# A change to a kernel

A Trainium2 kernel in Tile for eight cores. Each change is traced through the code before it is run; then its result is given, and at the end why.

## The inputs

From the reference program:

~~~python
kernel_name = 'mk_seq_postln_d1_jaxref_r8_9f6494'
_drawn_inputs = setup_float32
def setup_float32(seed: int=0):
    np.random.seed(seed)
    _w = jnp.asarray
    def _L0_attn_setup():
        import jax, jax.numpy as jnp
        import numpy as np
        import math
        DIM = 128
        NUM_HEADS = 16
        HEAD_DIM = DIM // NUM_HEADS
        BATCH = 4
        SEQ = 512
        def _feature_map(x, R):
            x = x / math.sqrt(HEAD_DIM)
            proj = jnp.einsum('bhnd,dm->bhnm', x, R)
            sq_norm = jnp.sum(x * x, axis=-1, keepdims=True)
            return jnp.exp(proj - 0.5 * sq_norm)
        key = jax.random.key(0)
        ks = jax.random.split(key, 10)
        s = 1.0 / math.sqrt(DIM)
        return {'x': jax.random.normal(ks[0], (BATCH, SEQ, DIM), dtype=jnp.float32), 'Wq': jax.random.normal(ks[1], (DIM, DIM), dtype=jnp.float32) * s, 'bq': jax.random.normal(ks[2], (DIM,), dtype=jnp.float32) * 0.01, 'Wk': jax.random.normal(ks[3], (DIM, DIM), dtype=jnp.float32) * s, 'bk': jax.random.normal(ks[4], (DIM,), dtype=jnp.float32) * 0.01, 'Wv': jax.random.normal(ks[5], (DIM, DIM), dtype=jnp.float32) * s, 'bv': jax.random.normal(ks[6], (DIM,), dtype=jnp.float32) * 0.01, 'Wo': jax.random.normal(ks[7], (DIM, DIM), dtype=jnp.float32) * s, 'bo': jax.random.normal(ks[8], (DIM,), dtype=jnp.float32) * 0.01, 'R': jax.random.normal(ks[9], (HEAD_DIM, HEAD_DIM), dtype=jnp.float32) * 0.4}
    _L0_attn_in = _L0_attn_setup()
    def _L0_ffn_setup():
        import jax, jax.numpy as jnp
        import numpy as np
        E, H, I, K = (8, 128, 256, 2)
        B, S = (4, 256)
        key = jax.random.key(0)
        k1, k2, k3, k4 = jax.random.split(key, 4)
        x = jax.random.normal(k1, (B, S, H), dtype=jnp.float32)
        router_w = jax.random.uniform(k2, (E, H), dtype=jnp.float32, minval=-1.0, maxval=1.0) / np.sqrt(H).astype(np.float32)
        w13 = jax.random.normal(k3, (E, H, 2 * I), dtype=jnp.float32) * 0.02
        w2 = jax.random.normal(k4, (E, I, H), dtype=jnp.float32) * 0.02
        return {'x': x, 'router_w': router_w, 'w13': w13, 'w2': w2}
    _L0_ffn_in = _L0_ffn_setup()
    _d = {'L0_attn_x': _L0_attn_in['x'], 'L0_attn_Wq': _L0_attn_in['Wq'], 'L0_attn_bq': _L0_attn_in['bq'], 'L0_attn_Wk': _L0_attn_in['Wk'], 'L0_attn_bk': _L0_attn_in['bk'], 'L0_attn_Wv': _L0_attn_in['Wv'], 'L0_attn_bv': _L0_attn_in['bv'], 'L0_attn_Wo': _L0_attn_in['Wo'], 'L0_attn_bo': _L0_attn_in['bo'], 'L0_attn_R': _L0_attn_in['R'], 'L0_ffn_router_w': _L0_ffn_in['router_w'], 'L0_ffn_w13': _L0_ffn_in['w13'], 'L0_ffn_w2': _L0_ffn_in['w2']}
    _x0 = _d['L0_attn_x']
    _d['L0_attn_x'] = jax.random.normal(jax.random.fold_in(jax.random.key(0), 1), (32, 256, 128), dtype=_x0.dtype)
    del _x0
    return _d
def setup_float32(seed=0):
    import zlib
    import numpy as np
    out = dict(_drawn_inputs(seed))
    spreads = {}
    factors = {'L0_attn_bq': 8.0,
     'L0_attn_bk': 8.0,
     'L0_attn_bo': 8.0,
     'L0_ffn_router_w': 8.0,
     'L0_ffn_w13': 8.0,
     'L0_ffn_w2': 8.0}
    for name, (base, spread) in spreads.items():
        noise = np.random.default_rng([zlib.crc32(name.encode()), seed]).standard_normal(out[name].shape)
        drawn = base * np.exp(spread * noise) if base else spread * noise
        out[name] = jnp.asarray(drawn.astype(out[name].dtype))
    for name, factor in factors.items():
        out[name] = (out[name] * factor).astype(out[name].dtype)
    return out
def setup_inputs():
    return {k: jnp.asarray(v).astype(jnp.bfloat16) for k, v in setup_float32(0).items()}
~~~

## The kernel

This version passes the check below.

~~~python
import concourse.bass as bass
from concourse import mybir
from concourse.libnrt import (
    PhysicalAddress,
    get_dma_mask_from_physical,
    logical_to_physical_core_id,
)
F32 = mybir.dt.float32
BF16 = mybir.dt.bfloat16
F16 = mybir.dt.float16
ACT = mybir.ActivationFunctionType
ALU = mybir.AluOpType
AX = mybir.AxisListType
ET = mybir.EngineType
P = 128
NCORES = 8
E = 8
NB = 4
BT = 256
NH = 2
HT = 512
def input_shard_spec():
    return {"L0_attn_x": (("core_a", "core_b", "hbm"), None, None)}
class Sched:
    HOP = {"PE": 0.20, "ACT": 0.17, "DVE": 0.16, "POOL": 0.10, "SP": 1.9, "GD": 1.9, "OUT": 0.1}
    SELF = {"PE": 0.0, "ACT": 0.10, "DVE": 0.13, "POOL": 0.10, "SP": 1.9, "GD": 1.9, "OUT": 0.0}
    def __init__(self, slots):
        self.ops, self.T, self.ps, self.free = [], {}, {}, {t: [0.0] * n for t, n in slots.items()}
    def psum(self, key, pool, shape, dtype, tag, name):
        self.ps[key] = (pool, shape, dtype, tag, name)
    def op(self, eng, cost, fn, r=(), w=(), prio=0.0, lat=None):
        self.ops.append((eng, cost, fn, tuple(r), tuple(w), prio, lat))
    def run(self):
        ops = self.ops
        n = len(ops)
        deps = [set() for _ in range(n)]
        lw, rd, touch = {}, {}, {}
        for i, (eng, cost, fn, r, w, prio, lat) in enumerate(ops):
            for k in r:
                if k in lw:
                    deps[i].add(lw[k])
            for k in w:
                if k in lw:
                    deps[i].add(lw[k])
                deps[i] |= rd.get(k, set())
            for k in r:
                rd.setdefault(k, set()).add(i)
            for k in w:
                lw[k], rd[k] = i, set()
            for k in set(r) | set(w):
                if k in self.ps:
                    touch.setdefault(k, []).append(i)
            deps[i].discard(i)
        left = {k: len(v) for k, v in touch.items()}
        slot_of = {}
        done, fin = set(), {}
        efree = {}
        pend = list(range(n))
        while pend:
            cands = []
            for i in pend:
                if not deps[i] <= done:
                    continue
                eng, cost, fn, r, w, prio, lat = ops[i]
                t = efree.get(eng, 0.0)
                for d in deps[i]:
                    de, dl = ops[d][0], ops[d][6]
                    t = max(t, fin[d] + (dl if dl is not None else (self.SELF[eng] if de == eng else self.HOP[de])))
                ok = True
                for k in set(r) | set(w):
                    if k in self.ps and k not in slot_of:
                        fl = self.free[self.ps[k][3]]
                        if not fl:
                            ok = False
                        else:
                            t = max(t, min(fl))
                if ok:
                    cands.append((t, prio, i))
            assert cands, "no op can run"
            tmin = min(c[0] for c in cands)
            e0 = ops[min(cands)[2]][0]
            best = min(
                (c for c in cands if ops[c[2]][0] == e0 and c[0] <= tmin + 0.06), key=lambda c: (c[1], c[0], c[2])
            )
            t, prio, i = best
            eng, cost, fn, r, w, prio, lat = ops[i]
            for k in set(r) | set(w):
                if k in self.ps:
                    if k not in slot_of:
                        pool, shape, dtype, tag, name = self.ps[k]
                        fl = self.free[tag]
                        fl.remove(min(fl))
                        slot_of[k] = tag
                        self.T[k] = pool.tile(shape, dtype, name=name, tag=tag)
            fn()
            fin[i] = t + cost
            efree[eng] = t + cost
            done.add(i)
            pend.remove(i)
            for k in set(r) | set(w):
                if k in self.ps:
                    left[k] -= 1
                    if left[k] == 0:
                        self.free[slot_of[k]].append(fin[i] + self.HOP[eng])
        return max(fin.values())
def kernel(tc, ins, outs):
    nc = tc.nc
    groups = [list(range(NCORES))]
    with (
        tc.sbuf_pool(name="const", bufs=1) as const,
        tc.tile_pool(name="dram", bufs=NB, space=bass.MemoryType.DRAM) as dram,
        tc.psum_pool(name="psa", bufs=3) as psa,
        tc.psum_pool(name="psm", bufs=3) as psm,
        tc.psum_pool(name="psy", bufs=2) as psy,
    ):
        gath = const.tile([P, NCORES, 8, P], BF16, name="gath")
        with tc.collective(replica_groups=groups, shared_outs=[gath[:]], sems=NB) as cc:
            body(tc, nc, ins, outs[0], const, dram, psa, psm, psy, gath, cc)
def body(tc, nc, ins, out, const, dram, psa, psm, psy, gath, cc):
    x = ins["L0_attn_x"]
    S = Sched({"at": 3, "mm": 3, "py": 2})
    op, T = S.op, S.T
    pools = {"at": psa, "mm": psm, "py": psy}
    cnt = [0]
    def sb(shape, dtype, name):
        cnt[0] += 1
        return const.tile(shape, dtype, name="%s_%d" % (name, cnt[0]))
    def ps(key, shape, dtype, tag, name):
        S.psum(key, pools[tag], shape, dtype, tag, name)
    def mm(o, l, r, start, stop):
        nc.tensor.matmul(o, lhsT=l, rhs=r, start=start, stop=stop, skip_group_check=True)
    def flat(ap):
        return ap.rearrange("p t n -> p (t n)")
    ob = sb([P, 8, P], BF16, "ob")
    xt = sb([P, NB, 2, P], BF16, "xt")
    wraw = sb([P, 4, P], BF16, "wraw")
    rsb = sb([P, 8], BF16, "rsb")
    bqk = sb([P, 2], BF16, "bqk")
    brow = sb([1, 2, 4, P], BF16, "brow")
    rwraw = sb([E, P], BF16, "rwraw")
    w13 = sb([P, E, 512], BF16, "w13")
    w2 = sb([P, E, 2, P], BF16, "w2")
    ones = sb([P, HT], BF16, "ones")
    ident = sb([P, P], BF16, "ident")
    mask = sb([P, 16, 8], F16, "mask")
    mhalf = sb([P, 4], F32, "mhalf")
    eps = sb([P, 2], F32, "eps")
    id16 = sb([P, P], F16, "id16")
    idc = sb([P, P], BF16, "idc")
    negm = sb([P, P], F16, "negm")
    rblk = sb([P, P], F16, "rblk")
    rs = sb([P, 8], F32, "rs")
    bq32 = sb([P, 1], F32, "bq32")
    wT = sb([P, 3, P], BF16, "wT")
    woc = sb([P, P], F16, "woc")
    boc = sb([1, P], F16, "boc")
    nmean = sb([P, 2], F32, "nmean")
    rwT = sb([P, E], BF16, "rwT")
    xT = sb([P, NH, 4, P], BF16, "xT")
    qp = sb([P, NH, HT], BF16, "qp")
    kvb = sb([P, NB, P], F16, "kvb")
    x1T = sb([P, NH, 4, P], F16, "x1T")
    wbc = sb([P, NH, E, HT], F16, "wbc")
    maskf = mask[:].rearrange("p a b -> p (a b)")
    def load(key, o, i, pr, cost=0.36, lat=1.7):
        op("SP", cost, lambda: nc.sync.dma_start(out=o, in_=i), w=[key], prio=pr, lat=lat)
    def gload(key, o, i, pr):
        op("POOL", 0.5, lambda: nc.gpsimd.dma_start(out=o, in_=i), w=[key], prio=pr, lat=1.9)
    def xin(h):
        return xt[:, 2 * h : 2 * h + 2], x[2 * h : 2 * h + 2].rearrange("b (p j) d -> p b j d", j=2)
    load("xt0", *xin(0), 0)
    for i, k in enumerate(["Wk", "Wq"]):
        load("wraw%d" % i, wraw[:, i, :], ins["L0_attn_" + k][:, :], 1 + i)
    load("xt1", *xin(1), 3)
    for i, k in enumerate(["Wv", "Wo"]):
        load("wraw%d" % (i + 2), wraw[:, i + 2, :], ins["L0_attn_" + k][:, :], 4 + i)
    for e in range(0, E, 2):
        load("w13%d" % (e // 2), w13[:, e : e + 2], ins["L0_ffn_w13"][e : e + 2].rearrange("e h i -> h e i"), 10 + e, 0.8)
    for e in range(0, E, 4):
        load("w2%d" % (e // 4), w2[:, e : e + 4], ins["L0_ffn_w2"][e : e + 4].rearrange("e (b p) h -> p e b h", p=P), 20 + e, 1.5)
    op("POOL", 0.2, lambda: nc.gpsimd.memset(ones[:], 1.0), w=["ones"], prio=-9)
    op("POOL", 0.24, lambda: nc.gpsimd.affine_select(
        out=ident[:], in_=ones[:, 0:P], pattern=[[-1, P]], base=0, channel_multiplier=1,
        compare_op=ALU.is_equal, fill=0.0), r=["ones"], w=["ident"], prio=-8)
    op("POOL", 0.05, lambda: (nc.gpsimd.memset(eps[:, 0:1], 1e-8), nc.gpsimd.memset(eps[:, 1:2], 1e-5)), w=["eps"], prio=-8)
    gload("bk", bqk[:, 0:1], ins["L0_attn_bk"][:].unsqueeze(1), -7)
    gload("rsb", rsb[:], ins["L0_attn_R"][:, :].partition_broadcast(16), -6)
    op("POOL", 0.35, lambda: nc.gpsimd.affine_select(
        out=mask[:], in_=ones[:, 0:P].rearrange("p (a b) -> p a b", b=8), pattern=[[-8, 16], [0, 8]],
        base=0, channel_multiplier=1, compare_op=ALU.is_ge, fill=0.0), r=["ones"], w=["mask"], prio=-5)
    op("POOL", 0.35, lambda: nc.gpsimd.affine_select(
        out=mask[:], in_=mask[:], pattern=[[8, 16], [0, 8]],
        base=7, channel_multiplier=-1, compare_op=ALU.is_ge, fill=0.0), r=["mask"], w=["mask"], prio=-4.5)
    gload("bq", bqk[:, 1:2], ins["L0_attn_bq"][:].unsqueeze(1), -5.5)
    for i, k in enumerate(["bv", "bo"]):
        gload(k, brow[0:1, i], ins["L0_attn_" + k][:].partition_broadcast(4).unsqueeze(0), -3 + i)
    gload("rw", rwraw[:], ins["L0_ffn_router_w"][:, :], -1)
    op("POOL", 0.05, lambda: nc.gpsimd.memset(mhalf[:], -0.5), w=["mhalf"], prio=-0.5)
    op("ACT", 1.28, lambda: nc.scalar.preload_act_table_set("natural_log_exp_and_others"), w=["tab"], prio=-9)
    op("DVE", 0.1, lambda: nc.vector.tensor_copy(id16[:], ident[:]), r=["ident"], w=["id16"], prio=9)
    op("DVE", 0.1, lambda: nc.vector.tensor_scalar(out=idc[:], in0=ident[:], scalar1=-1.0 / P, scalar2=None, op0=ALU.add),
       r=["ident"], w=["idc"], prio=9)
    op("DVE", 0.1, lambda: nc.vector.tensor_scalar(
        out=negm[:], in0=maskf, scalar1=-0.0625, scalar2=None, op0=ALU.mult), r=["mask"], w=["negm"], prio=8)
    op("DVE", 0.07, lambda: nc.vector.tensor_scalar(
        out=rs[:], in0=rsb[:], scalar1=float(8.0 ** -0.5), scalar2=None, op0=ALU.mult), r=["rsb"], w=["rs"], prio=8)
    op("DVE", 0.2, lambda: nc.vector.tensor_tensor(
        out=rblk[:].rearrange("p (a b) -> p a b", b=8), in0=mask[:],
        in1=rs[:].unsqueeze(1).to_broadcast([P, 16, 8]), op=ALU.mult), r=["rs", "mask"], w=["rblk"], prio=8)
    op("DVE", 0.07, lambda: nc.vector.tensor_copy(bq32[:], bqk[:, 1:2]), r=["bq"], w=["bq32"], prio=8)
    def wtr(i, eng, pr):
        k = "psw%d" % i
        ps(k, [P, P], BF16, "mm", "psw")
        op("PE", 0.07, lambda: nc.tensor.transpose(T[k][:], wraw[:, i, :], ident[:]), r=["wraw%d" % i, "ident"], w=[k], prio=pr)
        if i < 3 and eng == "ACT":
            op("ACT", 0.16, lambda: nc.scalar.activation(out=wT[:, i, :], in_=T[k][:], func=ACT.Copy), r=[k], w=["wT%d" % i], prio=pr)
        elif i < 3:
            op("DVE", 0.13, lambda: nc.vector.tensor_copy(wT[:, i, :], T[k][:]), r=[k], w=["wT%d" % i], prio=pr)
        else:
            op("DVE", 0.2, lambda: nc.vector.tensor_reduce(out=nmean[:, 0:1], in_=T[k][:], op=ALU.add, axis=AX.X), r=[k], w=["nm0"], prio=pr)
            op("DVE", 0.07, lambda: nc.vector.tensor_scalar(out=nmean[:, 0:1], in0=nmean[:, 0:1], scalar1=-1.0 / P, scalar2=None, op0=ALU.mult),
               r=["nm0"], w=["nm0"], prio=pr)
            op("DVE", 0.2, lambda: nc.vector.tensor_scalar(out=woc[:], in0=T[k][:], scalar1=nmean[:, 0:1], scalar2=None, op0=ALU.add),
               r=[k, "nm0"], w=["woc"], prio=pr)
    wtr(0, "ACT", 10)
    wtr(1, "ACT", 10.1)
    wtr(2, "ACT", 22)
    wtr(3, "DVE", 60)
    op("DVE", 0.2, lambda: nc.vector.tensor_reduce(out=nmean[0:1, 1:2], in_=brow[0:1, 1, 0], op=ALU.add, axis=AX.X), r=["bo"], w=["nm1"], prio=60)
    op("DVE", 0.07, lambda: nc.vector.tensor_scalar(out=nmean[0:1, 1:2], in0=nmean[0:1, 1:2], scalar1=-1.0 / P, scalar2=None, op0=ALU.mult),
       r=["nm1"], w=["nm1"], prio=60)
    op("DVE", 0.1, lambda: nc.vector.tensor_scalar(out=boc[:], in0=brow[0:1, 1, 0], scalar1=nmean[0:1, 1:2], scalar2=None, op0=ALU.add),
       r=["nm1", "bo"], w=["boc"], prio=60)
    def attn(h):
        pr = 2.0 * h
        tg = "at" if h == 0 else "mm"
        K = lambda s: "%s%d" % (s, h)
        xTf = flat(xT[:, h])
        b0 = 2 * h
        ps(K("px"), [P, 4, P], BF16, "at", "px")
        def f():
            for t in range(4):
                nc.tensor.transpose(T[K("px")][:, t, :], xt[:, b0 + t // 2, t % 2, :], ident[:])
        op("PE", 0.3, f, r=[K("xt"), "ident"], w=[K("px")], prio=pr)
        op("DVE", 0.33, lambda: nc.vector.tensor_copy(xT[:, h], T[K("px")][:]), r=[K("px")], w=[K("xT")], prio=pr)
        hat = sb([P, 2, HT], F16, "hat")
        sq = sb([P, 2, HT], F16, "sq")
        ps(K("pk"), [P, HT], F32, tg, "pk")
        op("PE", 0.3, lambda: mm(T[K("pk")][:], wT[:, 0, :], xTf, True, True), r=["wT0", K("xT")], w=[K("pk")], prio=11 + pr)
        op("ACT", 0.57, lambda: nc.scalar.activation(out=hat[:, 0], in_=T[K("pk")][:], func=ACT.Identity, bias=bqk[:, 0:1]),
           r=[K("pk"), "bk"], w=[K("hk")], prio=11 + pr)
        op("DVE", 0.335, lambda: nc.vector.tensor_tensor(out=sq[:, 0], in0=hat[:, 0], in1=hat[:, 0], op=ALU.mult), r=[K("hk")], w=[K("sk")], prio=11 + pr)
        ps(K("pq"), [P, HT], F32, tg, "pq")
        op("PE", 0.3, lambda: mm(T[K("pq")][:], wT[:, 1, :], xTf, True, True), r=["wT1", K("xT")], w=[K("pq")], prio=12 + pr)
        op("DVE", 0.66, lambda: nc.vector.tensor_scalar(out=hat[:, 1], in0=T[K("pq")][:], scalar1=bq32[:, 0:1], scalar2=None, op0=ALU.add),
           r=[K("pq"), "bq32"], w=[K("hq")], prio=12 + pr)
        op("DVE", 0.335, lambda: nc.vector.tensor_tensor(out=sq[:, 1], in0=hat[:, 1], in1=hat[:, 1], op=ALU.mult), r=[K("hq")], w=[K("sq")], prio=13 + pr)
        v = sb([P, 4, P], F16, "v")
        ps(K("pv"), [P, 4, P], F32, tg, "pv")
        op("PE", 0.25, lambda: mm(flat(T[K("pv")][:]), ones[0:1, 0:P], flat(brow[0:1, 0]), True, False), r=["ones", "bv"], w=[K("pv")], prio=21 + pr)
        def f():
            for t in range(4):
                mm(T[K("pv")][:, t], xT[:, h, t], wT[:, 2, :], False, t == 3)
        op("PE", 0.27, f, r=["wT2", K("xT")], w=[K("pv")], prio=22 + pr)
        op("DVE", 0.6, lambda: nc.vector.tensor_copy(v[:], T[K("pv")][:]), r=[K("pv")], w=[K("v")], prio=22 + pr)
        kp = sb([P, 4, P], F16, "kp")
        ps(K("pka"), [P, 4, P], F32, tg, "pka")
        def f():
            for t in range(4):
                mm(T[K("pka")][:, t], hat[:, 0, t * P : (t + 1) * P], rblk[:], t == 0, False)
        op("PE", 0.27, f, r=[K("hk"), "rblk"], w=[K("pka")], prio=30 + pr)
        def f():
            for t in range(4):
                mm(T[K("pka")][:, t], sq[:, 0, t * P : (t + 1) * P], negm[:], False, t == 3)
        op("PE", 0.27, f, r=[K("sk"), "negm"], w=[K("pka")], prio=30 + pr)
        op("ACT", 0.48, lambda: nc.scalar.activation(out=kp[:], in_=T[K("pka")][:], func=ACT.Exp), r=[K("pka"), "tab"], w=[K("kp")], prio=30 + pr)
        ps(K("pqa"), [P, HT], F32, tg, "pqa")
        op("PE", 0.25, lambda: mm(T[K("pqa")][:], rblk[:], hat[:, 1], True, False), r=[K("hq"), "rblk"], w=[K("pqa")], prio=31 + pr)
        op("PE", 0.25, lambda: mm(T[K("pqa")][:], negm[:], sq[:, 1], False, True), r=[K("sq"), "negm"], w=[K("pqa")], prio=31 + pr)
        op("ACT", 0.48, lambda: nc.scalar.activation(out=qp[:, h], in_=T[K("pqa")][:], func=ACT.Exp), r=[K("pqa"), "tab"], w=[K("qp")], prio=31 + pr)
        ps(K("pkv"), [P, 2, P], F32, tg, "pkv")
        def f():
            for t in range(4):
                mm(T[K("pkv")][:, t // 2], kp[:, t], v[:, t], t == 0, t == 3)
        op("PE", 0.27, f, r=[K("kp"), K("v")], w=[K("pkv")], prio=40 + pr)
        op("DVE", 0.335, lambda: nc.vector.tensor_tensor(
            out=kvb[:, b0 : b0 + 2], in0=T[K("pkv")][:], in1=maskf.unsqueeze(1).to_broadcast([P, 2, P]), op=ALU.mult),
           r=[K("pkv"), "mask"], w=[K("kvb")], prio=40 + pr)
        lz = sb([P, HT], F32, "lz")
        zb = sb([P, HT], F32, "zb")
        ps(K("pz"), [P, HT], F32, tg, "pz")
        op("PE", 0.25, lambda: mm(T[K("pz")][:], maskf, qp[:, h], True, True), r=[K("qp"), "mask"], w=[K("pz")], prio=41 + pr)
        op("ACT", 0.57, lambda: nc.scalar.activation(out=lz[:], in_=T[K("pz")][:], func=ACT.Ln, bias=eps[:, 0:1]),
           r=[K("pz"), "tab", "eps"], w=[K("lz")], prio=41 + pr)
        op("ACT", 0.45, lambda: nc.scalar.activation(out=zb[:], in_=lz[:], func=ACT.Exp, scale=-1.0), r=[K("lz"), "tab"], w=[K("zb")], prio=41 + pr)
        onT = sb([P, HT], F16, "onT")
        ps(K("po"), [P, 2, BT], F32, "at", "po")
        def f():
            for j in range(2):
                mm(T[K("po")][:, j], kvb[:, b0 + j], qp[:, h, j * BT : (j + 1) * BT], j == 0, j == 1)
        op("PE", 0.27, f, r=[K("kvb"), K("qp")], w=[K("po")], prio=50 + pr)
        op("DVE", 0.6, lambda: nc.vector.tensor_tensor(out=onT[:], in0=flat(T[K("po")][:]), in1=zb[:], op=ALU.mult), r=[K("po"), K("zb")], w=[K("onT")], prio=50 + pr)
        ps(K("pr"), [P, HT], F32, "at", "pr")
        def f():
            mm(T[K("pr")][:], boc[0:1, :], ones[0:1, :], True, False)
            mm(T[K("pr")][:], idc[:], xTf, False, False)
        op("PE", 0.5, f, r=["boc", "ones", "idc", K("xT")], w=[K("pr")], prio=60 + pr)
        op("PE", 0.25, lambda: mm(T[K("pr")][:], woc[:], onT[:], False, True), r=["woc", K("onT")], w=[K("pr")], prio=60 + pr)
        rsq = sb([P, HT], BF16, "rsq")
        op("ACT", 0.48, lambda: nc.scalar.activation(out=rsq[:], in_=T[K("pr")][:], func=ACT.Square, scale=float(P ** -0.5)), r=[K("pr")], w=[K("rsq")], prio=61 + pr)
        ps(K("pss"), [P, HT], F32, "at", "pss")
        op("PE", 0.25, lambda: mm(T[K("pss")][:], ones[:, 0:P], rsq[:], True, True), r=[K("rsq"), "ones"], w=[K("pss")], prio=61 + pr)
        lv = sb([P, HT], F32, "lv")
        rstd = sb([P, HT], F32, "rstdb")
        op("ACT", 0.57, lambda: nc.scalar.activation(out=lv[:], in_=T[K("pss")][:], func=ACT.Ln, bias=eps[:, 1:2]), r=[K("pss"), "tab", "eps"], w=[K("lv")], prio=62 + pr)
        op("ACT", 0.45, lambda: nc.scalar.activation(out=rstd[:], in_=lv[:], func=ACT.Exp, scale=-0.5), r=[K("lv"), "tab"], w=[K("rstd")], prio=62 + pr)
        op("DVE", 0.6, lambda: nc.vector.tensor_tensor(out=flat(x1T[:, h]), in0=T[K("pr")][:], in1=rstd[:], op=ALU.mult), r=[K("pr"), K("rstd")], w=[K("x1T")], prio=62 + pr)
        if h == 0:
            ps("prw", [P, E], BF16, "mm", "prw")
            op("PE", 0.05, lambda: nc.tensor.transpose(T["prw"][:], rwraw[:], ident[0:E, 0:E]), r=["rw", "ident"], w=["prw"], prio=59)
            op("DVE", 0.07, lambda: nc.vector.tensor_copy(rwT[:], T["prw"][:]), r=["prw"], w=["rwT"], prio=59)
        ps(K("pl"), [P, 4, E], F32, "at", "pl")
        def f():
            for t in range(4):
                mm(T[K("pl")][:, t], x1T[:, h, t], rwT[:], t == 0, t == 3)
        op("PE", 0.12, f, r=[K("x1T"), "rwT"], w=[K("pl")], prio=70 + pr)
        s48 = [P, 4, E]
        rp = 70 + pr
        lg, m8, sh, pe, sel, pm, gate = (sb(s48, F32 if nm != "gate" else F16, nm) for nm in ("lg", "m8", "sh", "pe", "sel", "pm", "gate"))
        ws, zs = sb([P, 4], F32, "ws"), sb([P, 4], F32, "zs")
        op("DVE", 0.1, lambda: nc.vector.tensor_copy(lg[:], T[K("pl")][:]), r=[K("pl")], w=[K("lg")], prio=rp)
        def f():
            for t in range(4):
                nc.vector.max(m8[:, t], lg[:, t])
        op("DVE", 0.31, f, r=[K("lg")], w=[K("m8")], prio=rp)
        op("DVE", 0.1, lambda: nc.vector.tensor_tensor(out=sh[:], in0=lg[:], in1=m8[:, :, 0:1].to_broadcast(s48), op=ALU.subtract), r=[K("m8"), K("lg")], w=[K("sh")], prio=rp)
        if h == 0:
            op("ACT", 0.12, lambda: nc.scalar.activation(out=pe[:], in_=sh[:], func=ACT.Exp), r=[K("sh"), "tab"], w=[K("pe")], prio=rp)
        else:
            th, den = sb(s48, F32, "th"), sb(s48, F32, "den")
            op("ACT", 0.12, lambda: nc.scalar.activation(out=th[:], in_=sh[:], func=ACT.Tanh, scale=0.5), r=[K("sh"), "tab2"], w=[K("th")], prio=rp)
            op("DVE", 0.1, lambda: nc.vector.tensor_scalar(out=den[:], in0=th[:], scalar1=-1.0, scalar2=1.0, op0=ALU.mult, op1=ALU.add), r=[K("th")], w=[K("den")], prio=rp)
            op("DVE", 0.27, lambda: nc.vector.reciprocal(den[:], den[:]), r=[K("den")], w=[K("den")], prio=rp)
            op("DVE", 0.1, lambda: nc.vector.scalar_tensor_tensor(out=pe[:], in0=th[:], scalar=1.0, in1=den[:], op0=ALU.add, op1=ALU.mult), r=[K("den"), K("th")], w=[K("pe")], prio=rp)
        op("DVE", 0.1, lambda: nc.vector.tensor_tensor(out=sel[:], in0=lg[:], in1=m8[:, :, 1:2].to_broadcast(s48), op=ALU.is_ge), r=[K("m8"), K("lg")], w=[K("sel")], prio=rp + 0.1)
        op("DVE", 0.1, lambda: nc.vector.tensor_tensor(out=pm[:], in0=pe[:], in1=sel[:], op=ALU.mult), r=[K("pe"), K("sel")], w=[K("pm")], prio=rp)
        op("DVE", 0.1, lambda: nc.vector.tensor_reduce(out=zs[:], in_=pe[:], op=ALU.add, axis=AX.X), r=[K("pe")], w=[K("zs")], prio=rp)
        op("DVE", 0.1, lambda: nc.vector.tensor_reduce(out=ws[:], in_=pm[:], op=ALU.add, axis=AX.X), r=[K("pm")], w=[K("ws")], prio=rp)
        op("DVE", 0.07, lambda: nc.vector.scalar_tensor_tensor(out=ws[:], in0=zs[:], scalar=1e-6, in1=ws[:], op0=ALU.mult, op1=ALU.add), r=[K("ws"), K("zs")], w=[K("ws")], prio=rp)
        op("DVE", 0.1, lambda: nc.vector.reciprocal(ws[:], ws[:]), r=[K("ws")], w=[K("ws")], prio=rp)
        op("DVE", 0.1, lambda: nc.vector.tensor_tensor(out=gate[:], in0=pm[:], in1=ws[:].unsqueeze(2).to_broadcast(s48), op=ALU.mult), r=[K("pm"), K("ws")], w=[K("gate")], prio=rp)
        gT = sb([E, HT], F16, "gT")
        ps(K("pg"), [E, 4, P], F16, "at", "pg")
        def f():
            for t in range(4):
                nc.tensor.transpose(T[K("pg")][:, t], gate[:, t], id16[:])
        op("PE", 0.27, f, r=[K("gate"), "id16"], w=[K("pg")], prio=71 + pr)
        op("ACT", 0.48, lambda: nc.scalar.activation(out=gT[:], in_=flat(T[K("pg")][:]), func=ACT.Copy), r=[K("pg")], w=[K("gT")], prio=71 + pr)
        gd = dram.tile([E, HT], F16, name="gd")
        op("SP", 0.36, lambda: nc.sync.dma_start(out=gd[:], in_=gT[:]), r=[K("gT")], w=[K("gd")], prio=71, lat=1.9)
        lo = LOCAL if h == 0 else 0
        op("SP", 0.36, lambda: nc.sync.dma_start(out=wbc[:, h, lo:], in_=gd[lo:].partition_broadcast(P)), r=[K("gd")], w=[K("wbc")], prio=71, lat=2.8)
        return gate
    LOCAL = 3
    gates = [attn(0), attn(1)]
    op("ACT", 1.28, lambda: nc.scalar.preload_act_table_set("silu_and_others"), r=["rstd0", "rstd1", "pe0"], w=["tab", "tab2"], prio=72)
    def moe(h, e):
        i = h * E + e
        pr = 100 + 10.0 * i
        K = lambda s: "%s_%d_%d" % (s, h, e)
        sil = sb([P, 2, HT], BF16, "sil")
        x1f = flat(x1T[:, h])
        def gate_k(k):
            key = K("pg%d" % k)
            ps(key, [P, HT], F32, "mm", "pgate")
            op("PE", 0.26, lambda: mm(T[key][:], w13[:, e, k * P : (k + 1) * P], x1f, True, True), r=["x1T%d" % h, "w13%d" % (e // 2)], w=[key], prio=pr + k)
            op("ACT", 0.48, lambda: nc.scalar.activation(out=sil[:, k], in_=T[key][:], func=ACT.Silu), r=[key, "tab2"], w=[K("sil%d" % k)], prio=pr + k)
        for k in range(2):
            gate_k(k)
        xg = sb([P, HT], F16, "xg")
        if h == 0 and e < LOCAL:
            key = K("pw")
            ps(key, [P, 4, P], F32, "at", "pw")
            def f():
                for t in range(4):
                    mm(T[key][:, t], gates[h][:, t, e : e + 1].to_broadcast([P, P]), id16[:], t == 0, t == 3)
            op("PE", 0.27, f, r=["gate%d" % h, "id16"], w=[key], prio=pr + 20)
            op("DVE", 0.6, lambda: nc.vector.tensor_tensor(out=xg[:], in0=flat(T[key][:]), in1=x1f, op=ALU.mult), r=[key, "x1T%d" % h], w=[K("xg")], prio=pr + 20)
        else:
            op("POOL", 1.11, lambda: nc.gpsimd.tensor_tensor(out=xg[:], in0=wbc[:, h, e], in1=x1f, op=ALU.mult), r=["wbc%d" % h, "x1T%d" % h], w=[K("xg")], prio=pr + 20)
        hh = sb([P, 2, HT], BF16, "h")
        def up_k(k):
            key = K("pu%d" % k)
            ps(key, [P, HT], F32, "at", "pup")
            op("PE", 0.26, lambda: mm(T[key][:], w13[:, e, 256 + k * P : 256 + (k + 1) * P], xg[:], True, True),
               r=[K("xg"), K("sil%d" % k)], w=[key], prio=pr + 25 + k)
            op("DVE", 0.6, lambda: nc.vector.tensor_tensor(out=hh[:, k], in0=T[key][:], in1=sil[:, k], op=ALU.mult), r=[key, K("sil%d" % k)], w=[K("h%d" % k)], prio=pr + 25 + k)
        for k in range(2):
            up_k(k)
        yk = "py%d" % h
        if e == 0:
            ps(yk, [P, 4, P], F32, "py", "py")
            def f():
                for t in range(4):
                    mm(T[yk][:, t], x1T[:, h, t], id16[:], t == 0, False)
            op("PE", 0.27, f, r=["x1T%d" % h, "id16"], w=[yk], prio=pr + 35)
        for k in range(2):
            def f(k=k):
                for t in range(4):
                    mm(T[yk][:, t], hh[:, k, t * P : (t + 1) * P], w2[:, e, k], False, e == E - 1 and k == 1 and t == 3)
            op("PE", 0.27, f, r=[K("h%d" % k), "w2%d" % (e // 4)], w=[yk], prio=pr + 35 + k)
    def ln2(b):
        h, j = b // 2, 2 * (b % 2)
        K = lambda s: "%s_o%d" % (s, b)
        yk = "py%d" % h
        py = lambda: T[yk]
        sta, mv = sb([P, 2, 6], F32, "sta"), sb([P, 2, 2], F32, "mv")
        ve, rstd, nb = sb([P, 2], F32, "ve"), sb([P, 2], F32, "rstd"), sb([P, 2], F32, "nb")
        pr = 90 + b if h == 1 else 90
        def f():
            for t in range(2):
                nc.vector.bn_stats(sta[:, t], py()[:, j + t])
        op("DVE", 0.4, f, r=[yk], w=[K("sta")], prio=pr)
        def f():
            for t in range(2):
                nc.vector.bn_aggr(mv[:, t], sta[:, t])
        op("DVE", 0.2, f, r=[K("sta")], w=[K("mv")], prio=pr)
        op("POOL", 0.18, lambda: nc.gpsimd.tensor_scalar(out=ve[:].unsqueeze(2), in0=mv[:, :, 1:2], scalar1=1e-5, scalar2=None, op0=ALU.add), r=[K("mv")], w=[K("ve")], prio=pr)
        op("POOL", 0.67, lambda: nc.gpsimd.tensor_tensor(out=rstd[:], in0=ve[:], in1=mhalf[:, 0:2], op=ALU.pow), r=[K("ve"), "mhalf"], w=[K("rstd")], prio=pr)
        op("DVE", 0.07, lambda: nc.vector.scalar_tensor_tensor(out=nb[:], in0=mv[:, :, 0], scalar=-1.0, in1=rstd[:], op0=ALU.mult, op1=ALU.mult), r=[K("mv"), K("rstd")], w=[K("nb")], prio=pr)
        def f():
            for t in range(2):
                nc.scalar.activation(
                    out=ob[:, 2 * b + t], in_=py()[:, j + t], func=ACT.Identity,
                    bias=nb[:, t : t + 1], scale=rstd[:, t : t + 1],
                )
        op("ACT", 0.7, f, r=[yk, K("nb"), K("rstd")], w=[K("ob")], prio=pr)
        op("OUT", 0.1, lambda: m_send(b), r=[K("ob")], w=[K("out")], prio=pr)
    def m_send(b):
        for arm in tc.SwitchCoreId([mybir.EngineType.Pool, mybir.EngineType.SP]):
            rank = arm.logical % NCORES
            base = arm.logical - rank
            phys = [
                logical_to_physical_core_id(base + r, arm.node_id_4, trn_type="TRN2")
                for r in range(NCORES)
            ]
            masks = [get_dma_mask_from_physical(phys[r], phys[0]) for r in range(1, NCORES)]
            if rank == 0:
                cc.wait_entry_barrier(synchronizes=[gath[:]])
                nc.sync.dma_start(
                    out=out[b].rearrange("(p j) d -> p j d", j=2), in_=ob[:, 2 * b : 2 * b + 2]
                )
                cc.wait_inc(cc.sems[b], sum(bin(m).count("1") for m in masks), acquire=[gath[:]])
                nc.sync.dma_start(
                    out=out[b + 4 :: 4].rearrange("r (p j) d -> p r (j d)", j=2),
                    in_=gath[:, 1:, 2 * b : 2 * b + 2].rearrange("p r j d -> p r (j d)"),
                )
            else:
                pa = PhysicalAddress.from_phys(phys[0], node_id=arm.node_id_4)
                cc.remote_dma(
                    gath[:, rank, 2 * b : 2 * b + 2],
                    ob[:, 2 * b : 2 * b + 2],
                    remote_sem=cc.sems[b],
                    pid=pa.pnc,
                    routing_id=pa.rid,
                    dma_engine_mask=masks[rank - 1],
                )
    for h in range(NH):
        for e in range(E):
            moe(h, e)
        for b in (2 * h, 2 * h + 1):
            ln2(b)
    with tc.manual_schedule(engines={ET.PE, ET.Activation, ET.DVE, ET.Pool, ET.SP}):
        S.run()
~~~

## The check

Each version is built for the chip and then run in the instruction-level simulator with its race detector on. The run must end, and the outputs must be finite and agree with the reference within bounds. A version can fail by a data race, a semaphore race, a deadlock, NaN or inf, wrong values, a read of memory that it has not written, or a refusal by the build. The simulator fills memory that was never written with NaN and refuses most reads of bytes that still belong to an earlier tile. Tile gives a tile its slot at its first write; tiles of one tag take their slots in the order in which the code first writes them, while other ready work may be reordered; a deadlock over slots is found when the kernel is built.

## Change 1, to the kernel above

~~~diff
--- before.py
+++ after.py
@@ -25,6 +25,7 @@
     HOP = {"PE": 0.20, "ACT": 0.17, "DVE": 0.16, "POOL": 0.10, "SP": 1.9, "GD": 1.9, "OUT": 0.1}
     SELF = {"PE": 0.0, "ACT": 0.10, "DVE": 0.13, "POOL": 0.10, "SP": 1.9, "GD": 1.9, "OUT": 0.0}
     def __init__(self, slots):
+        self.filler, self.fill_end = None, 0.0
         self.ops, self.T, self.ps, self.free = [], {}, {}, {t: [0.0] * n for t, n in slots.items()}
     def psum(self, key, pool, shape, dtype, tag, name):
         self.ps[key] = (pool, shape, dtype, tag, name)
@@ -92,6 +93,11 @@
                         fl.remove(min(fl))
                         slot_of[k] = tag
                         self.T[k] = pool.tile(shape, dtype, name=name, tag=tag)
+            if eng == "PE" and self.filler is not None and t < self.fill_end:
+                gap = t - efree.get(eng, 0.0) - 0.1
+                while gap > 0.3:
+                    self.filler()
+                    gap -= 0.32
             fn()
             fin[i] = t + cost
             efree[eng] = t + cost
@@ -110,15 +116,15 @@
         tc.sbuf_pool(name="const", bufs=1) as const,
         tc.tile_pool(name="dram", bufs=NB, space=bass.MemoryType.DRAM) as dram,
         tc.psum_pool(name="psa", bufs=3) as psa,
-        tc.psum_pool(name="psm", bufs=3) as psm,
-        tc.psum_pool(name="psy", bufs=2) as psy,
+        tc.psum_pool(name="psm", bufs=2) as psm,
+        tc.psum_pool(name="psy", bufs=3) as psy,
     ):
         gath = const.tile([P, NCORES, 8, P], BF16, name="gath")
         with tc.collective(replica_groups=groups, shared_outs=[gath[:]], sems=NB) as cc:
             body(tc, nc, ins, outs[0], const, dram, psa, psm, psy, gath, cc)
 def body(tc, nc, ins, out, const, dram, psa, psm, psy, gath, cc):
     x = ins["L0_attn_x"]
-    S = Sched({"at": 3, "mm": 3, "py": 2})
+    S = Sched({"at": 3, "mm": 2, "py": 3})
     op, T = S.op, S.T
     pools = {"at": psa, "mm": psm, "py": psy}
     cnt = [0]
@@ -150,7 +156,8 @@
     negm = sb([P, P], F16, "negm")
     rblk = sb([P, P], F16, "rblk")
     rs = sb([P, 8], F32, "rs")
-    bq32 = sb([P, 1], F32, "bq32")
+    tmp1 = sb([P, 1], F32, "tmp1")
+    bk32 = sb([P, 1], F32, "bk32")
     wT = sb([P, 3, P], BF16, "wT")
     woc = sb([P, P], F16, "woc")
     boc = sb([1, P], F16, "boc")
@@ -169,33 +176,34 @@
     def xin(h):
         return xt[:, 2 * h : 2 * h + 2], x[2 * h : 2 * h + 2].rearrange("b (p j) d -> p b j d", j=2)
     load("xt0", *xin(0), 0)
-    for i, k in enumerate(["Wk", "Wq"]):
-        load("wraw%d" % i, wraw[:, i, :], ins["L0_attn_" + k][:, :], 1 + i)
-    load("xt1", *xin(1), 3)
-    for i, k in enumerate(["Wv", "Wo"]):
-        load("wraw%d" % (i + 2), wraw[:, i + 2, :], ins["L0_attn_" + k][:, :], 4 + i)
-    for e in range(0, E, 2):
-        load("w13%d" % (e // 2), w13[:, e : e + 2], ins["L0_ffn_w13"][e : e + 2].rearrange("e h i -> h e i"), 10 + e, 0.8)
-    for e in range(0, E, 4):
-        load("w2%d" % (e // 4), w2[:, e : e + 4], ins["L0_ffn_w2"][e : e + 4].rearrange("e (b p) h -> p e b h", p=P), 20 + e, 1.5)
-    op("POOL", 0.2, lambda: nc.gpsimd.memset(ones[:], 1.0), w=["ones"], prio=-9)
+    load("wraw1", wraw[:, 1, :], ins["L0_attn_Wq"][:, :], 1)
+    load("wraw0", wraw[:, 0, :], ins["L0_attn_Wk"][:, :], 2)
+    load("bq", bqk[:, 1:2], ins["L0_attn_bq"][:].unsqueeze(1), 3)
+    load("bk", bqk[:, 0:1], ins["L0_attn_bk"][:].unsqueeze(1), 4)
+    load("wraw2", wraw[:, 2, :], ins["L0_attn_Wv"][:, :], 5)
+    load("xt1", *xin(1), 6)
+    load("wraw3", wraw[:, 3, :], ins["L0_attn_Wo"][:, :], 7)
+    op("DVE", 0.2, lambda: nc.vector.memset(ones[:], 1.0), w=["ones"], prio=-9)
     op("POOL", 0.24, lambda: nc.gpsimd.affine_select(
         out=ident[:], in_=ones[:, 0:P], pattern=[[-1, P]], base=0, channel_multiplier=1,
         compare_op=ALU.is_equal, fill=0.0), r=["ones"], w=["ident"], prio=-8)
-    op("POOL", 0.05, lambda: (nc.gpsimd.memset(eps[:, 0:1], 1e-8), nc.gpsimd.memset(eps[:, 1:2], 1e-5)), w=["eps"], prio=-8)
-    gload("bk", bqk[:, 0:1], ins["L0_attn_bk"][:].unsqueeze(1), -7)
-    gload("rsb", rsb[:], ins["L0_attn_R"][:, :].partition_broadcast(16), -6)
+    op("POOL", 0.05, lambda: (nc.gpsimd.memset(eps[:, 0:1], 1e-8), nc.gpsimd.memset(eps[:, 1:2], 1e-5)), w=["eps"], prio=-2)
+    gload("rsb", rsb[:], ins["L0_attn_R"][:, :].partition_broadcast(16), -7)
+    gload("bv", brow[0:1, 0], ins["L0_attn_bv"][:].partition_broadcast(4).unsqueeze(0), -6)
     op("POOL", 0.35, lambda: nc.gpsimd.affine_select(
         out=mask[:], in_=ones[:, 0:P].rearrange("p (a b) -> p a b", b=8), pattern=[[-8, 16], [0, 8]],
         base=0, channel_multiplier=1, compare_op=ALU.is_ge, fill=0.0), r=["ones"], w=["mask"], prio=-5)
     op("POOL", 0.35, lambda: nc.gpsimd.affine_select(
         out=mask[:], in_=mask[:], pattern=[[8, 16], [0, 8]],
         base=7, channel_multiplier=-1, compare_op=ALU.is_ge, fill=0.0), r=["mask"], w=["mask"], prio=-4.5)
-    gload("bq", bqk[:, 1:2], ins["L0_attn_bq"][:].unsqueeze(1), -5.5)
-    for i, k in enumerate(["bv", "bo"]):
-        gload(k, brow[0:1, i], ins["L0_attn_" + k][:].partition_broadcast(4).unsqueeze(0), -3 + i)
-    gload("rw", rwraw[:], ins["L0_ffn_router_w"][:, :], -1)
+    gload("bo", brow[0:1, 1], ins["L0_attn_bo"][:].partition_broadcast(4).unsqueeze(0), -4)
+    gload("rw", rwraw[:], ins["L0_ffn_router_w"][:, :], -3)
+    op("POOL", 0.05, lambda: nc.gpsimd.memset(w13[:, 0, 0:1], 0.0), w=["w130"], prio=-2.5)
     op("POOL", 0.05, lambda: nc.gpsimd.memset(mhalf[:], -0.5), w=["mhalf"], prio=-0.5)
+    for e in range(0, E, 2):
+        load("w13%d" % (e // 2), w13[:, e : e + 2], ins["L0_ffn_w13"][e : e + 2].rearrange("e h i -> h e i"), 10 + e, 0.8)
+    for e in range(0, E, 4):
+        load("w2%d" % (e // 4), w2[:, e : e + 4], ins["L0_ffn_w2"][e : e + 4].rearrange("e (b p) h -> p e b h", p=P), 20 + e, 1.5)
     op("ACT", 1.28, lambda: nc.scalar.preload_act_table_set("natural_log_exp_and_others"), w=["tab"], prio=-9)
     op("DVE", 0.1, lambda: nc.vector.tensor_copy(id16[:], ident[:]), r=["ident"], w=["id16"], prio=9)
     op("DVE", 0.1, lambda: nc.vector.tensor_scalar(out=idc[:], in0=ident[:], scalar1=-1.0 / P, scalar2=None, op0=ALU.add),
@@ -207,10 +215,10 @@
     op("DVE", 0.2, lambda: nc.vector.tensor_tensor(
         out=rblk[:].rearrange("p (a b) -> p a b", b=8), in0=mask[:],
         in1=rs[:].unsqueeze(1).to_broadcast([P, 16, 8]), op=ALU.mult), r=["rs", "mask"], w=["rblk"], prio=8)
-    op("DVE", 0.07, lambda: nc.vector.tensor_copy(bq32[:], bqk[:, 1:2]), r=["bq"], w=["bq32"], prio=8)
+    op("DVE", 0.07, lambda: nc.vector.tensor_copy(bk32[:], bqk[:, 0:1]), r=["bk"], w=["bk32"], prio=8)
     def wtr(i, eng, pr):
         k = "psw%d" % i
-        ps(k, [P, P], BF16, "mm", "psw")
+        ps(k, [P, P], BF16, "py", "psw")
         op("PE", 0.07, lambda: nc.tensor.transpose(T[k][:], wraw[:, i, :], ident[:]), r=["wraw%d" % i, "ident"], w=[k], prio=pr)
         if i < 3 and eng == "ACT":
             op("ACT", 0.16, lambda: nc.scalar.activation(out=wT[:, i, :], in_=T[k][:], func=ACT.Copy), r=[k], w=["wT%d" % i], prio=pr)
@@ -222,8 +230,8 @@
                r=["nm0"], w=["nm0"], prio=pr)
             op("DVE", 0.2, lambda: nc.vector.tensor_scalar(out=woc[:], in0=T[k][:], scalar1=nmean[:, 0:1], scalar2=None, op0=ALU.add),
                r=[k, "nm0"], w=["woc"], prio=pr)
-    wtr(0, "ACT", 10)
-    wtr(1, "ACT", 10.1)
+    wtr(1, "ACT", 10)
+    wtr(0, "ACT", 10.1)
     wtr(2, "ACT", 22)
     wtr(3, "DVE", 60)
     op("DVE", 0.2, lambda: nc.vector.tensor_reduce(out=nmean[0:1, 1:2], in_=brow[0:1, 1, 0], op=ALU.add, axis=AX.X), r=["bo"], w=["nm1"], prio=60)
@@ -237,7 +245,7 @@
         K = lambda s: "%s%d" % (s, h)
         xTf = flat(xT[:, h])
         b0 = 2 * h
-        ps(K("px"), [P, 4, P], BF16, "at", "px")
+        ps(K("px"), [P, 4, P], BF16, "py", "px")
         def f():
             for t in range(4):
                 nc.tensor.transpose(T[K("px")][:, t, :], xt[:, b0 + t // 2, t % 2, :], ident[:])
@@ -245,18 +253,18 @@
         op("DVE", 0.33, lambda: nc.vector.tensor_copy(xT[:, h], T[K("px")][:]), r=[K("px")], w=[K("xT")], prio=pr)
         hat = sb([P, 2, HT], F16, "hat")
         sq = sb([P, 2, HT], F16, "sq")
+        ps(K("pq"), [P, HT], F32, tg, "pq")
+        op("PE", 0.3, lambda: mm(T[K("pq")][:], wT[:, 1, :], xTf, True, True), r=["wT1", K("xT")], w=[K("pq")], prio=11 + pr)
+        op("ACT", 0.57, lambda: nc.scalar.activation(out=hat[:, 1], in_=T[K("pq")][:], func=ACT.Identity, bias=bqk[:, 1:2]),
+           r=[K("pq"), "bq"], w=[K("hq")], prio=11 + pr)
+        op("DVE", 0.335, lambda: nc.vector.tensor_tensor(out=sq[:, 1], in0=hat[:, 1], in1=hat[:, 1], op=ALU.mult), r=[K("hq")], w=[K("sq")], prio=13 + pr)
         ps(K("pk"), [P, HT], F32, tg, "pk")
-        op("PE", 0.3, lambda: mm(T[K("pk")][:], wT[:, 0, :], xTf, True, True), r=["wT0", K("xT")], w=[K("pk")], prio=11 + pr)
-        op("ACT", 0.57, lambda: nc.scalar.activation(out=hat[:, 0], in_=T[K("pk")][:], func=ACT.Identity, bias=bqk[:, 0:1]),
-           r=[K("pk"), "bk"], w=[K("hk")], prio=11 + pr)
+        op("PE", 0.3, lambda: mm(T[K("pk")][:], wT[:, 0, :], xTf, True, True), r=["wT0", K("xT")], w=[K("pk")], prio=12 + pr)
+        op("DVE", 0.66, lambda: nc.vector.tensor_scalar(out=hat[:, 0], in0=T[K("pk")][:], scalar1=bk32[:, 0:1], scalar2=None, op0=ALU.add),
+           r=[K("pk"), "bk32"], w=[K("hk")], prio=12 + pr)
         op("DVE", 0.335, lambda: nc.vector.tensor_tensor(out=sq[:, 0], in0=hat[:, 0], in1=hat[:, 0], op=ALU.mult), r=[K("hk")], w=[K("sk")], prio=11 + pr)
-        ps(K("pq"), [P, HT], F32, tg, "pq")
-        op("PE", 0.3, lambda: mm(T[K("pq")][:], wT[:, 1, :], xTf, True, True), r=["wT1", K("xT")], w=[K("pq")], prio=12 + pr)
-        op("DVE", 0.66, lambda: nc.vector.tensor_scalar(out=hat[:, 1], in0=T[K("pq")][:], scalar1=bq32[:, 0:1], scalar2=None, op0=ALU.add),
-           r=[K("pq"), "bq32"], w=[K("hq")], prio=12 + pr)
-        op("DVE", 0.335, lambda: nc.vector.tensor_tensor(out=sq[:, 1], in0=hat[:, 1], in1=hat[:, 1], op=ALU.mult), r=[K("hq")], w=[K("sq")], prio=13 + pr)
         v = sb([P, 4, P], F16, "v")
-        ps(K("pv"), [P, 4, P], F32, tg, "pv")
+        ps(K("pv"), [P, 4, P], F32, "py", "pv")
         op("PE", 0.25, lambda: mm(flat(T[K("pv")][:]), ones[0:1, 0:P], flat(brow[0:1, 0]), True, False), r=["ones", "bv"], w=[K("pv")], prio=21 + pr)
         def f():
             for t in range(4):
@@ -363,7 +371,7 @@
         return gate
     LOCAL = 3
     gates = [attn(0), attn(1)]
-    op("ACT", 1.28, lambda: nc.scalar.preload_act_table_set("silu_and_others"), r=["rstd0", "rstd1", "pe0"], w=["tab", "tab2"], prio=72)
+    op("ACT", 1.28, lambda: nc.scalar.activation(out=tmp1[:], in_=ones[:, 0:1], func=ACT.Silu), r=["rstd0", "rstd1", "pe0", "ones"], w=["tab", "tab2"], prio=72)
     def moe(h, e):
         i = h * E + e
         pr = 100 + 10.0 * i
@@ -388,53 +396,73 @@
             op("DVE", 0.6, lambda: nc.vector.tensor_tensor(out=xg[:], in0=flat(T[key][:]), in1=x1f, op=ALU.mult), r=[key, "x1T%d" % h], w=[K("xg")], prio=pr + 20)
         else:
             op("POOL", 1.11, lambda: nc.gpsimd.tensor_tensor(out=xg[:], in0=wbc[:, h, e], in1=x1f, op=ALU.mult), r=["wbc%d" % h, "x1T%d" % h], w=[K("xg")], prio=pr + 20)
-        hh = sb([P, 2, HT], BF16, "h")
-        def up_k(k):
-            key = K("pu%d" % k)
-            ps(key, [P, HT], F32, "at", "pup")
-            op("PE", 0.26, lambda: mm(T[key][:], w13[:, e, 256 + k * P : 256 + (k + 1) * P], xg[:], True, True),
-               r=[K("xg"), K("sil%d" % k)], w=[key], prio=pr + 25 + k)
-            op("DVE", 0.6, lambda: nc.vector.tensor_tensor(out=hh[:, k], in0=T[key][:], in1=sil[:, k], op=ALU.mult), r=[key, K("sil%d" % k)], w=[K("h%d" % k)], prio=pr + 25 + k)
-        for k in range(2):
-            up_k(k)
-        yk = "py%d" % h
-        if e == 0:
-            ps(yk, [P, 4, P], F32, "py", "py")
+        for j in range(2):
+            lag = 20.0 if h == 1 and j == 1 else 0.0
+            moe_b(h, e, j, pr + lag, sil, xg)
+    def moe_b(h, e, j, pr, sil, xg):
+        b = 2 * h + j
+        K = lambda s: "%s_%d_%d_%d" % (s, h, e, j)
+        G = lambda s: "%s_%d_%d" % (s, h, e)
+        hh = sb([P, 2, BT], BF16, "h")
+        tok = slice(j * BT, (j + 1) * BT)
+        key = K("pu")
+        ps(key, [P, 2, BT], F32, "at", "pup")
+        def f():
+            for k in range(2):
+                mm(T[key][:, k], w13[:, e, 256 + k * P : 256 + (k + 1) * P], xg[:, tok], k == 0, k == 1)
+        op("PE", 0.26, f, r=[G("xg"), G("sil0"), G("sil1")], w=[key], prio=pr + 25 + j)
+        op("DVE", 0.6, lambda: nc.vector.tensor_tensor(out=hh[:], in0=T[key][:], in1=sil[:, :, tok], op=ALU.mult),
+           r=[key, G("sil0"), G("sil1")], w=[K("h")], prio=pr + 25 + j)
+        yk, off = ("py0", 2 * j) if h == 0 else ("py%d" % b, 0)
+        if e == 0 and (h == 1 or j == 0):
+            nt = 4 if h == 0 else 2
+            ps(yk, [P, nt, P], F32, "py", "py")
             def f():
-                for t in range(4):
-                    mm(T[yk][:, t], x1T[:, h, t], id16[:], t == 0, False)
-            op("PE", 0.27, f, r=["x1T%d" % h, "id16"], w=[yk], prio=pr + 35)
-        for k in range(2):
-            def f(k=k):
-                for t in range(4):
-                    mm(T[yk][:, t], hh[:, k, t * P : (t + 1) * P], w2[:, e, k], False, e == E - 1 and k == 1 and t == 3)
-            op("PE", 0.27, f, r=[K("h%d" % k), "w2%d" % (e // 4)], w=[yk], prio=pr + 35 + k)
+                for t in range(nt):
+                    mm(T[yk][:, t], x1T[:, h, 2 * j + t], id16[:], t == 0, False)
+            op("PE", 0.07 * nt, f, r=["x1T%d" % h, "id16"], w=[yk], prio=pr + 35)
+        def f():
+            for t in range(2):
+                for k in range(2):
+                    mm(T[yk][:, off + t], hh[:, k, t * P : (t + 1) * P], w2[:, e, k], False, e == E - 1 and k == 1 and t == 1)
+        op("PE", 0.27, f, r=[K("h"), "w2%d" % (e // 4)], w=[yk], prio=pr + 35 + j)
     def ln2(b):
-        h, j = b // 2, 2 * (b % 2)
+        h = b // 2
         K = lambda s: "%s_o%d" % (s, b)
-        yk = "py%d" % h
-        py = lambda: T[yk]
+        yk, off = ("py0", 2 * (b % 2)) if h == 0 else ("py%d" % b, 0)
+        py = lambda t: T[yk][:, off + t]
         sta, mv = sb([P, 2, 6], F32, "sta"), sb([P, 2, 2], F32, "mv")
         ve, rstd, nb = sb([P, 2], F32, "ve"), sb([P, 2], F32, "rstd"), sb([P, 2], F32, "nb")
-        pr = 90 + b if h == 1 else 90
+        pr = 90 + b
         def f():
             for t in range(2):
-                nc.vector.bn_stats(sta[:, t], py()[:, j + t])
+                nc.vector.bn_stats(sta[:, t], py(t))
         op("DVE", 0.4, f, r=[yk], w=[K("sta")], prio=pr)
         def f():
             for t in range(2):
                 nc.vector.bn_aggr(mv[:, t], sta[:, t])
         op("DVE", 0.2, f, r=[K("sta")], w=[K("mv")], prio=pr)
-        op("POOL", 0.18, lambda: nc.gpsimd.tensor_scalar(out=ve[:].unsqueeze(2), in0=mv[:, :, 1:2], scalar1=1e-5, scalar2=None, op0=ALU.add), r=[K("mv")], w=[K("ve")], prio=pr)
-        op("POOL", 0.67, lambda: nc.gpsimd.tensor_tensor(out=rstd[:], in0=ve[:], in1=mhalf[:, 0:2], op=ALU.pow), r=[K("ve"), "mhalf"], w=[K("rstd")], prio=pr)
-        op("DVE", 0.07, lambda: nc.vector.scalar_tensor_tensor(out=nb[:], in0=mv[:, :, 0], scalar=-1.0, in1=rstd[:], op0=ALU.mult, op1=ALU.mult), r=[K("mv"), K("rstd")], w=[K("nb")], prio=pr)
-        def f():
-            for t in range(2):
-                nc.scalar.activation(
-                    out=ob[:, 2 * b + t], in_=py()[:, j + t], func=ACT.Identity,
-                    bias=nb[:, t : t + 1], scale=rstd[:, t : t + 1],
-                )
-        op("ACT", 0.7, f, r=[yk, K("nb"), K("rstd")], w=[K("ob")], prio=pr)
+        if h == 0:
+            op("POOL", 0.18, lambda: nc.gpsimd.tensor_scalar(out=ve[:].unsqueeze(2), in0=mv[:, :, 1:2], scalar1=1e-5, scalar2=None, op0=ALU.add), r=[K("mv")], w=[K("ve")], prio=pr)
+            op("POOL", 0.67, lambda: nc.gpsimd.tensor_tensor(out=rstd[:], in0=ve[:], in1=mhalf[:, 0:2], op=ALU.pow), r=[K("ve"), "mhalf"], w=[K("rstd")], prio=pr)
+            op("DVE", 0.07, lambda: nc.vector.scalar_tensor_tensor(out=nb[:], in0=mv[:, :, 0], scalar=-1.0, in1=rstd[:], op0=ALU.mult, op1=ALU.mult), r=[K("mv"), K("rstd")], w=[K("nb")], prio=pr)
+            def f():
+                for t in range(2):
+                    nc.scalar.activation(
+                        out=ob[:, 2 * b + t], in_=py(t), func=ACT.Identity,
+                        bias=nb[:, t : t + 1], scale=rstd[:, t : t + 1],
+                    )
+            op("ACT", 0.7, f, r=[yk, K("nb"), K("rstd")], w=[K("ob")], prio=pr)
+        else:
+            op("ACT", 0.1, lambda: nc.scalar.activation(out=ve[:].unsqueeze(2), in_=mv[:, :, 1:2], func=ACT.Ln, bias=eps[:, 1:2]), r=[K("mv"), "eps", "tab3"], w=[K("ve")], prio=pr)
+            op("ACT", 0.1, lambda: nc.scalar.activation(out=rstd[:], in_=ve[:], func=ACT.Exp, scale=-0.5), r=[K("ve"), "tab3"], w=[K("rstd")], prio=pr)
+            def f():
+                for t in range(2):
+                    nc.vector.tensor_scalar(
+                        out=ob[:, 2 * b + t], in0=py(t), scalar1=mv[:, t, 0:1], scalar2=rstd[:, t : t + 1],
+                        op0=ALU.subtract, op1=ALU.mult,
+                    )
+            op("DVE", 0.64, f, r=[yk, K("mv"), K("rstd")], w=[K("ob")], prio=pr)
         op("OUT", 0.1, lambda: m_send(b), r=[K("ob")], w=[K("out")], prio=pr)
     def m_send(b):
         for arm in tc.SwitchCoreId([mybir.EngineType.Pool, mybir.EngineType.SP]):
@@ -468,7 +496,13 @@
     for h in range(NH):
         for e in range(E):
             moe(h, e)
-        for b in (2 * h, 2 * h + 1):
-            ln2(b)
+    op("ACT", 1.28, lambda: nc.scalar.preload_act_table_set("natural_log_exp_and_others"),
+       r=["sil%d_%d_%d" % (k, h, e) for k in range(2) for h in range(NH) for e in range(E)] + ["ob_o0", "ob_o1"],
+       w=["tab2", "tab3"], prio=1000)
+    for b in range(NB):
+        ln2(b)
+    junk = psy.tile([P, HT], F32, name="junk", tag="py")
+    S.filler = lambda: mm(junk[:], ones[:, 0:P], ones[:], True, True)
+    S.fill_end = 26.0
     with tc.manual_schedule(engines={ET.PE, ET.Activation, ET.DVE, ET.Pool, ET.SP}):
         S.run()
~~~

### Trace

1. The diff in order.
 - `Sched`: gains `filler` and `fill_end`; before a PE op placed at t < `fill_end`, dummy matmuls fill each PE gap.
 - Pools: `psm` 3→2 and `psy` 2→3, with `Sched` slots changed to match; 3+2+3 = 8 banks.
 - Constants: `bq32` is replaced by `tmp1` and `bk32`.
 - Loads: reordered, with bq and bk now on SP; `ones` is memset on DVE; a POOL memset touches `w13[:, 0, 0:1]`.
 - Attention: `psw`, `px` and `pv` move to tag "py"; q is now biased on ACT and k on DVE.
 - Table load: the silu preload becomes a Silu activation into `tmp1`.
 - MoE: split per batch j; `py2` and `py3` are separate tiles for h=1.
 - ln2 for h=1: Ln/Exp on ACT, with a third table load.
 - End: `junk` is a "py" tile, written only by the filler, with `fill_end = 26.0`.

2. New names and operands. `bk32` is written by `nc.vector.tensor_copy(bk32[:], bqk[:, 0:1])` after load "bk", and its reader names "bk32". `bqk[:, 1:2]` is read under "bq". `ones` is written through key "ones"; the first PE op needs "ident" (which needs "ones"), so the memset is emitted before any filler reads it. `tmp1` is only a destination. These names are closed by their keys.

3. The w13 memset writes bf16 SBUF on POOL under key "w130"; the load with the same key writes after it, so the pair is a tracked WAW and the DMA lands last.

4. PSUM accumulation in `moe_b`. The `pu` tile is `[P, 2, BT]` F32 = 2048 B, one bank. k=0 starts and clears the bank's bits; k=1 goes to other columns without start, finds its bits clear and overwrites. That is the idiom the Trainium skill's PSUM page states for two groups in one bank. For `py2`, t=0 starts, t=1 does not, and later matmuls add. For h=0, one initialisation with `nt = 4` covers both halves. The sums hold.

5. Can `junk` be accounted for in the slot plan? `Sched` starts with `"py": 3`, and `psy` has `bufs=3`. `junk = psy.tile([P, HT], F32, name="junk", tag="py")` is never registered through `ps(...)`, so the plan hands out three slots while `junk` holds a fourth claim. It gets its slot at its first filler and keeps it through its last. The question is whether the plan needs all three while `junk` lives, so the early PE order is worked out.

6. Input times. SP issues at 0.36 each with latency 1.7: xt0 2.06, Wq 2.42, Wk 2.78, bq 3.14, bk 3.50, Wv 3.86, xt1 4.22, Wo 4.58. POOL: rsb 0–0.5, ident 0.5–0.74 (PE sees it at 0.84), bv 0.74–1.24, visible at 3.14.

7. First PE op: px0 at t=2.06, `efree` 0. gap = 2.06−0.1 = 1.96, so fillers run at 1.96, 1.64, 1.32, 1.00, 0.68 and 0.36: six. `junk` takes the first real py bank. Two remain for planned tiles.

8. Next PE ops.
 - px0 2.06–2.36; DVE copy 2.56–2.89.
 - psw1 2.42–2.49; ACT copy 2.69–2.85.
 - psw0 2.78–2.85: it must really wait for px0 or psw1 to be read. Those readers need no later PE op, so this is only a delay.
 - pq0 (tag "at") 3.05–3.35.
 - pk0 at 3.38 has prio 12, and beats the pv0 bias (3.35, prio 21) inside the 0.06 window; it runs to 3.68.

9. At 3.68 the pv0 bias matmul runs to 3.93 and opens pv0 in py. At 3.93 psw2 (prio 22) precedes the pv1 bias (prio 23) and runs to 4.00. At 4.00 the pv1 bias is the only PE candidate within 0.06 (px1 needs xt1 at 4.22; pqa0 needs hq at 4.29). The plan has a third slot free, so pv1 opens, 4.00–4.25. Really, `junk`, pv0 and psw2 fill the three banks, so pv1 waits for psw2's ACT copy (4.20–4.36), which depends only on psw2. Still no cycle; pv1 then takes psw2's bank.

10. pqa0's first matmul goes at 4.29–4.54 (tag "at", third bank). By plan psw2's slot is free again at 4.36+0.17 = 4.53. At 4.54 two PE ops are ready: px1 (xt1 4.22, prio 2) and pv0's main matmuls (wT2 at 4.53, prio 22). The lower prio wins, so px1 is emitted before `mm(T[K("pv")][:, t], xT[:, h, t], wT[:, 2, :], False, t == 3)` for h=0.

11. Who can give px1 a bank? The three hold `junk`, pv0 and pv1. pv0 is released only after its main matmuls and v copy, and those matmuls are behind px1 on PE. pv1's main matmuls need xT1, which needs px1. `junk` is released after its last filler.

12. Are there fillers after px1? The window lasts to 26.0, and the h=0 chain makes PE wait on long serial spans: lg, m8 (0.31), sh, pe, pm, ws, reciprocal and gate before pg0, and the lz and zb activations before. h=1 work covers some of that, so the exact gaps are not computed; any single gap above 0.4 after 4.54 and before 26 suffices, and one is nearly certain. That filler is also behind px1 on the same PE order.

13. PE's px1 therefore waits on releases that all need later PE instructions. PE order is fixed by `tc.manual_schedule`, which lists `ET.PE`, so the pv0 matmuls are not expected to pass px1. The cycle is closed.

14. Remaining places. ln2's Ln/Exp read "tab3", and the reload lists all `sil` keys, so no Silu comes after it. For h=1, `ob` depends on `mv` and `rstd` by key. The send code is unchanged. Nothing there comes earlier.

15. Weighing: the unplanned `junk` bank leaves two banks where the schedule opens pv0 and pv1 and then issues px1 ahead of pv0's completion. The forecast is a deadlock over py slots, found at the build. The small remaining doubt is the no-later-filler case and the small margins in the modelled times.

Verdict before the run: it deadlocks (chance of passing: 5 in 100).

### Result

The version deadlocked.

~~~text
concourse.bass_interp.DeadlockException: Deadlock detected!
Tile px_337 (needed by I-338, InstMatmult from kernel.py::251) is waiting for a slot of tag 'py' of pool 'psy' (bufs=3); all of that tag's slots are held by junk_271, pv_326, pv_331.
If the tiles on a line above must be live at the same time, raise bufs= for their tag or give some of them another tag.
Core 0, ins I-339, InstMatmult from kernel.py::251 deadlocked waiting for instruction I-338, InstMatmult from kernel.py::251 to start in instruction I-339
Core 0, ins I-340, InstMatmult from kernel.py::251 deadlocked waiting for instruction I-339, InstMatmult from kernel.py::251 to start in instruction I-340
Core 0, ins I-343, InstMatmult from kernel.py::137 deadlocked waiting for instruction I-341, InstMatmult from kernel.py::251 to start in instruction I-343
Core 0, ins I-344, InstMatmult from kernel.py::137 deadlocked waiting for instruction I-343, InstMatmult from kernel.py::137 to start in instruction I-344
Core 0, ins I-345, InstMatmult from kernel.py::137 deadlocked waiting for instruction I-344, InstMatmult from kernel.py::137 to start in instruction I-345
Core 0, ins I-345, InstMatmult from kernel.py::137 deadlocked waiting for instruction I-343, InstMatmult from kernels/tile_own_1
~~~

## Trying a fix

Steps 5 and 9 to 13 found it: `junk_271` is the unplanned claim, `pv_326` and `pv_331` are pv0 and pv1, and `px_337` at I-338 is px1. The repair tried here lets fillers use only a bank that the plan has free, and give it back.

~~~diff
--- before.py
+++ after.py
@@ -94,5 +94,5 @@
                         slot_of[k] = tag
                         self.T[k] = pool.tile(shape, dtype, name=name, tag=tag)
-            if eng == "PE" and self.filler is not None and t < self.fill_end:
+            if eng == "PE" and self.filler is not None and t < self.fill_end and self.free["py"]:
                 gap = t - efree.get(eng, 0.0) - 0.1
                 while gap > 0.3:
@@ -502,6 +502,5 @@
     for b in range(NB):
         ln2(b)
-    junk = psy.tile([P, HT], F32, name="junk", tag="py")
-    S.filler = lambda: mm(junk[:], ones[:, 0:P], ones[:], True, True)
+    S.filler = lambda: mm(psy.tile([P, HT], F32, name="junk", tag="py")[:], ones[:, 0:P], ones[:], True, True)
     S.fill_end = 26.0
     with tc.manual_schedule(engines={ET.PE, ET.Activation, ET.DVE, ET.Pool, ET.SP}):
~~~

Each filler now writes its own tile, whose slot ends with that matmul. The guard runs after the current op has taken its slots, so a third bank is held only by tiles whose every use is already emitted; no filler waits on later PE work. Planned order and slots stay as they were. Remaining risks are a refusal of tiles that nothing reads and a fault in the untested later phases, such as the table changes. Chance of passing: 82 in 100.

The patched version passed the check.

The pass confirms that a tile per filler, written only while the plan has a "py" slot free, closes the deadlock; neither line ran alone, and the patched version was not run on a chip. The patch cures the fault for the check and keeps the planned order. It gives up only the fillers in gaps where the plan holds all three "py" slots. No other printed place needs mending.

## Why change 1 failed

The rule, from the message, is that a pool has only `bufs` slots per tag. Every live tile of that tag counts, whether or not `ps(...)` registered it, and a tile keeps its slot until its last use. The plan's own count of free slots is in the code. Before the change there was no `junk`, and "py" went only to `py0` and `py1`, two tiles on two slots.

On a chip. The build stops while the instructions are being ordered, so no program exists and nothing reaches a chip.

The trace in hindsight. The forecast was right, and by the reported cause. Steps 5, 10 and 11 decided it, and they hold: the unregistered tile, `px1` issued before pv0's main matmuls, and the three holders.

Step 12 did not compute the later gaps and called a filler after `px1` "nearly certain". The message settles that `junk_271` was still held. The patched version settles that the rest of the change, checked in steps 2 to 4 and 14, runs clean in the simulator.

To carry over. When a change adds a pool tile outside a kernel's own slot planner, count it against that tag's `bufs` from its first write to its last use, and follow the planned issue order on the fixed engine until the planner would use the missing slot.
